# A change to a kernel

A Trainium2 kernel in raw Bass. Each change is traced through the code before it is run; then its result is given, and at the end why.

## The inputs

From the reference program:

~~~python
kernel_name = 'mk_perceiver_d2_seqx_r8_9b854c'
~~~

The reference program's inputs, by name, type and shape:

~~~text
x: float32 [128, 32, 128]
ctx_1024: float32 [128, 257, 128]
mask_1x1xSxS2_fk0: float32 [1, 1, 32, 257]
mask_BxS2_bk0: bool [128, 257]
L0_attn_w_qkv: float32 [128, 3072]
L0_attn_w_out: float32 [1024, 128]
L0_attn_b_out: float32 [128]
L0_ffn_ln1_weight: float32 [128]
L0_ffn_ln1_bias: float32 [128]
L0_ffn_ln2_weight: float32 [128]
L0_ffn_ln2_bias: float32 [128]
L0_ffn_qkv_weight: float32 [192, 128]
L0_ffn_proj_weight: float32 [128, 128]
L0_ffn_router_weight: float32 [128, 8]
L0_ffn_moe_w1: float32 [8, 128, 256]
L0_ffn_moe_w2: float32 [8, 256, 128]
L1_xattn_Wq: float32 [128, 128]
L1_xattn_Wk: float32 [128, 128]
L1_xattn_Wv: float32 [128, 128]
L1_xattn_Wo: float32 [128, 128]
L1_attn_norm_w: float32 [128]
L1_attn_Wq: float32 [128, 1024]
L1_attn_Wkv: float32 [128, 1024]
L1_attn_Wout: float32 [512, 128]
L1_attn_q_gamma: float32 [16, 64]
L1_attn_k_gamma: float32 [8, 64]
L1_ffn_w1s: float32 [128, 512]
L1_ffn_w2s: float32 [128, 512]
L1_ffn_w3s: float32 [512, 128]
L1_ffn_W1: float32 [8, 128, 512]
L1_ffn_W2: float32 [8, 128, 512]
L1_ffn_W3: float32 [8, 512, 128]
L1_ffn_Wg: float32 [128, 8]
~~~

## The kernel

This version passes the check below. Parts that the changes do not touch are left out, as marked.

~~~python
from contextlib import ExitStack
import numpy as np
import concourse.bass as bass
from concourse import mybir
ALU = mybir.AluOpType
ACT = mybir.ActivationFunctionType
F32 = mybir.dt.float32
U8 = mybir.dt.uint8
U32 = mybir.dt.uint32
AX = mybir.AxisListType.X
P = 128
B, S, D = 128, 32, 128
NT = B * S // P
# ... lines 14 to 19 left out
ST = NT + 8
# ... lines 21 to 23 left out
def steps(eng, n, body, ways=2):
    assert (n - 4) % ways == 0
    for t in range(3):
        body(t, t % ways, t == 0, False)
    with eng.Fori(0, (n - 4) // ways) as i:
        for w in range(ways):
            body(ways * i + 3 + w, (3 + w) % ways, False, False)
    body(n - 1, (n - 1) % ways, False, True)
# ... lines 32 to 35 left out
def wait_apart(eng, sem, value):
    wait(eng, sem, value)
    if not isinstance(value, int):
        eng.wait_ge(sem, 1)
def ts(t, w):
    return bass.ds(t * w, w)
# ... lines 42 to 58 left out
def residual_tile(dve, k, t, add, chain, done, late=1):
# ... lines 60 to 94 left out
def stage_ctx_glu(nc, k, x, ident, ctxN, ctx_last, ahead):
    NC, LAST = 2, J - 1
    JF = NC * P
    with ExitStack() as ctx:
        def sb(name, shape, dt=F32):
            return ctx.enter_context(nc.sbuf_tensor("glu_" + name, shape, dt))
        sems, scope = [], ExitStack()
        def sem(name):
            sems.append(scope.enter_context(nc.semaphore("glu_" + name)))
            return sems[-1]
        WAYS = 4
# ... lines 106 to 115 left out
        FIRST = WAYS
        GROUPS = ((0, FIRST), (4, 12), (12, 22), (22, 32))
        dve_waited, pool_waited = sem("dve_waited"), sem("pool_waited")
# ... lines 119 to 128 left out
        turned = sem("x_transposed")
# ... lines 130 to 143 left out
        def _(sp):
            clear_stale(sp, k)
            def load(t, slot):
                sp.dma_start(cN[slot][:, :, :], ctxN[t]).then_inc(landed[slot], 16)
# ... lines 148 to 150 left out
            def load_x(g):
                lo, hi = GROUPS[g]
# ... lines 153 to 183 left out
            def transpose(t, slot):
                pe.wait_ge(normed, t + 1)
                wait(pe, xt_ready, t)
                pe.transpose(pX[:, 0:P], xn[slot % 2][:, :], k.ident[:, :]).then_inc(turned, 1)
# ... lines 188 to 219 left out
            def body(t, slot):
                nxt, second = after(t, slot, 1), after(t, slot, 2)
                if isinstance(t, int) and t == 0:
                    pe.wait_ge(ident_landed, 16)
                    pe.wait_ge(lasts_landed, 16)
                    pe.transpose(pG[:, 0:P], lN[:, :], k.ident[:, :]).then_inc(lasts_turned, 1)
                    for b in range(BT):
                        ctx_transpose(t, slot, b)
                    transpose(t, slot)
                    transpose(*nxt)
                    h(t, slot)
                if nxt:
                    for b in range(BT):
                        ctx_transpose(*nxt, b)
                if not (isinstance(t, int) and t == 0):
                    y(t - 1, (slot - 1) % WAYS)
                g_transpose(t, slot)
                if nxt:
                    h(*nxt)
                if second:
                    transpose(*second)
# ... lines 241 to 260 left out
            def body(t, slot):
                nxt, second = after(t, slot, 1), after(t, slot, 2)
                if isinstance(t, int) and t == 0:
                    act.wait_ge(lasts_turned, 1)
                    act.activation(lT[:, :], pG[:, 0:P], ACT.Copy).then_inc(lasts_copied, 1)
                    ctx_copy(t, slot, 0)
                    ctx_copy(t, slot, 2)
                    copy(t, slot)
                    copy(*nxt)
                    gelu(t, slot)
                if nxt:
                    ctx_copy(*nxt, 0)
                    ctx_copy(*nxt, 2)
                g_copy(t, slot)
                if nxt:
                    gelu(*nxt)
                if second:
                    copy(*second)
# ... lines 279 to 358 left out
            def body(t, slot):
                nxt, fourth = after(t, slot, 1), after(t, slot, FIRST)
                if isinstance(t, int) and t == 0:
                    for n in range(FIRST):
                        deviation(n, n)
                    pool.wait_ge(lasts_copied, 1)
                    put_last(t, slot)
                if nxt:
                    put_last(*nxt)
                if fourth:
                    deviation(*fourth)
# ... lines 370 to 374 left out
def stage_linear_attention(nc, k, w, wo, bo, ahead):
    H, DH = 16, 64
    HALF = 8
    W = HALF * DH
    NC = W // P
    SCALE = DH ** -0.5
    with ExitStack() as ctx:
        def sb(name, shape, dt=F32):
            return ctx.enter_context(nc.sbuf_tensor("lin_" + name, shape, dt))
        sems, scope = [], ExitStack()
        def sem(name):
            sems.append(scope.enter_context(nc.semaphore("lin_" + name)))
            return sems[-1]
# ... lines 388 to 411 left out
        turned = sem("x_transposed")
# ... lines 413 to 420 left out
        x_kept, pool_waited = sem("x_kept"), sem("pool_waited")
# ... lines 422 to 438 left out
        def _(pe):
# ... lines 440 to 454 left out
            def wv_transpose():
                for c in range(2 * NC):
                    pe.transpose(pZ[c // NC][:, c % NC * P:(c % NC + 1) * P],
                                 w[:, 2, c // NC, c % NC * P:(c % NC + 1) * P], k.ident[:, :]).then_inc(wv_turned, 1)
# ... lines 459 to 472 left out
            def a(t, h):
# ... lines 474 to 478 left out
                pe.sem_inc(pe_waited, 1)
# ... lines 480 to 488 left out
            def z(t, slot, h):
# ... lines 490 to 493 left out
                pe.sem_inc(pe_waited, 1)
# ... lines 495 to 508 left out
            def body(t, slot, first, last):
# ... lines 510 to 512 left out
                for h in range(2):
                    before = (t, 0) if h else (t - 1, 1)
# ... lines 515 to 544 left out
        def _(act):
            def x_copy(t, slot):
                act.wait_ge(turned, t + 1)
# ... lines 548 to 572 left out
            def body(t, slot, first, last):
                if first:
                    x_copy(t, slot)
                for h in range(2):
                    u = unit(t, h)
                    before = (t, 0) if h else (t - 1, 1)
# ... lines 579 to 600 left out
        def _(pool):
# ... lines 602 to 605 left out
            def body(t, slot, first, last):
                pool.wait_ge(normed, t + 1)
                pool.tensor_tensor(k.X[:, t, :], k.X[:, t, :], bo[:, :], ALU.add).then_inc(biased, 1)
                wait(pool, z_made, 2 * (t - 1))
                pool.sem_inc(pool_waited, 1)
                pool.tensor_copy(xk[slot][:, :], xn[slot][:, :]).then_inc(x_kept, 1)
                for h in range(2):
                    u = unit(t, h)
                    if h or not first:
                        k_norm(u - 1, 1 - h)
                    pool.wait_ge(qrec, u + 1)
                    wait(pool, qt_made, u - 1)
                    pool.tensor_tensor(qn[h][:, :, :], qs[h][:, :, :], spread(rq[h][:, :], DH),
                                       ALU.mult).then_inc(qnorm, 1)
                if last:
                    k_norm(unit(t, 1), 1)
            steps(pool, NT, body)
        @block.vector
        def _(dve):
            def norm(t, slot):
                wait(dve, turned, t - 1)
# ... lines 627 to 640 left out
            def body(t, slot, first, last):
# ... lines 642 to 674 left out
                if last:
                    k_sum(unit(t, 1), 1)
                    k_recip(unit(t, 1), 1)
                    aggregate(dve, k, added, 2 * NT - 4, 0, NT - 2)
# ... lines 679 to 685 stand in the diff
    CLAMP = 50.0
    SCALE = DH ** -0.5
    V1 = DH + 1
    with ExitStack() as ctx:
        def sb(name, shape, dt=F32):
            return ctx.enter_context(nc.sbuf_tensor("gqa_" + name, shape, dt))
        sems, scope = [], ExitStack()
        def sem(name):
            sems.append(scope.enter_context(nc.semaphore("gqa_" + name)))
            return sems[-1]
# ... lines 696 to 712 left out
        on = [sb(f"o_head{i}", [P, 2, 4, DH]) for i in range(2)]
# ... lines 714 to 722 left out
        normed, turned, xt_ready = sem("x_normed"), sem("x_transposed"), sem("xT_copied")
# ... lines 724 to 727 left out
        s_made, tanhed, exped, masked = sem("scores_made"), sem("tanh_done"), sem("exp_done"), sem("p_masked")
        pv_made, recip, onorm, osum = sem("pv_made"), sem("recip_done"), sem("o_normed"), sem("o_summed")
# ... lines 730 to 737 stand in the diff
            return (t - (n - h + 1) // 2, (h - n) % 2)
        def v_slot(t, h, slot, n):
            return 2 * ((slot + (n - h + 1) // 2) % 2) + (h - n) % 2
        @block.sync
        def _(sp):
            clear_stale(sp, k)
# ... lines 744 to 752 stand in the diff
            def x_transpose(t, slot):
                pe.wait_ge(normed, t + 1)
                pe.transpose(pKV[1][:, 0:P], xn[slot][:, :], k.ident[:, :]).then_inc(turned, 1)
            def q(t, slot, h):
# ... lines 757 to 763 left out
                pe.matmul(pQ[h][:, :], xT[slot][:, :], w_q[:, h, :], start=True, stop=True).then_inc(q_made, 1)
            def kv(t, slot, h, last):
                if h and not last:
                    pe.wait_ge(xt_ready, t + 2)
                pe.matmul(pKV[h][:, :], xT[slot][:, :], w_kv[:, h, :], start=True, stop=True).then_inc(kv_made, 1)
# ... lines 769 to 779 left out
            def scores(t, h):
# ... lines 781 to 784 left out
                pe.sem_inc(pe_waited, 1)
# ... lines 786 to 793 left out
            def pv(t, h, vs, tanhs):
# ... lines 795 to 797 left out
                for part in (1, 0):
                    if part == 0:
                        pe.wait_ge(tanhed, tanhs)
                    pe.sem_inc(pe_waited, 1)
# ... lines 802 to 856 left out
        def _(act):
            def x_copy(t, slot):
                act.wait_ge(turned, t + 1)
                wait(act, kv_made, 2 * (t - 2) + 2)
                act.activation(xT[slot][:, :], pKV[1][:, 0:P], ACT.Copy, scale=nw[:, 0:1]).then_inc(xt_ready, 1)
# ... lines 862 to 911 left out
        def _(pool):
# ... lines 913 to 920 left out
            def p_mask(t, h):
                u = unit(t, h)
                pool.wait_ge(exped, u + 1)
                wait(pool, pv_made, u - 1)
                pool.tensor_tensor(pm[h][:, :, :], ex[h][:, :, :], mask[:, :].unsqueeze(1).broadcast_to([P, H, S]),
# ... lines 926 to 932 stand in the diff
                    pool.wait_ge(const_set, 5)
                for h in range(2):
                    u = unit(t, h)
                    if not first and not (h == 0 and isinstance(t, int) and t < 2):
                        o_sum(*((t - 1, 1 - slot, 0) if h else (t - 2, slot, 1)))
                    pool.wait_ge(smin, u + 1)
                    wait(pool, scaled, 2 * u - 2)
                    pool.tensor_tensor(rn[h][:, :], sm[h][:, :], half_neg[:, :], ALU.pow).then_inc(rnorm, 1)
                    if h or not first:
                        p_mask(*ago(t, h, 1))
                if last:
                    o_sum(t - 1, 1 - slot, 1)
                    p_mask(t, 1)
                    o_sum(t, slot, 0)
                    o_sum(t, slot, 1)
            steps(pool, NT, body)
        @block.vector
        def _(dve):
            def norm(t, slot):
                wait(dve, turned, t - 1)
# ... lines 953 to 971 left out
            def o_norm(t, h):
# ... lines 973 to 977 left out
                dve.tensor_tensor(on[h][:, :, :, :], out_both[:, :, :, 0:DH],
                                  rs[h][:, :, :].unsqueeze(3).broadcast_to([P, 2, 4, DH]), ALU.mult).then_inc(onorm, 1)
# ... lines 980 to 1025 left out
def stage_norm_transpose(nc, k, name, src, rows, wb=None, wr=None, hidden=False):
    with ExitStack() as ctx:
        def sb(nm, shape, dt=F32):
            return ctx.enter_context(nc.sbuf_tensor(f"{name}_{nm}", shape, dt))
        def sem(nm):
            return k.semaphore(f"{name}_{nm}")
        pT, pL = k.bank[0:3], k.bank[3]
        normed, turned, copied = sem("normed"), sem("transposed"), sem("copied")
        rstd = k.MS if hidden else k.RSTD
# ... lines 1035 to 1037 left out
        def _(pe):
            def logits(t):
                pe.wait_ge(copied, t + 1)
                pe.matmul(pL[:, 8 * t:8 * t + 8], k.LT[:, t, :], wr[:, :], start=True, stop=True).then_inc(l_made, 1)
# ... lines 1042 to 1048 stand in the diff
                logits(NT - 2)
                logits(NT - 1)
        @block.scalar
        def _(act):
            for t in range(NT):
                act.wait_ge(turned, t + 1)
                if wb is not None:
                    act.activation(k.LT[:, t, :], pT[t % 3][:, 0:P], ACT.Identity, bias=wb[:, 1:2],
                                   scale=wb[:, 0:1]).then_inc(copied, 1)
                else:
                    act.activation(k.LT[:, t, :], pT[t % 3][:, 0:P], ACT.Copy).then_inc(copied, 1)
# ... lines 1060 to 1066 stand in the diff
                dve.tensor_copy(k.LG[:, :, :], pL[:, 0:8 * NT].rearrange("p (t e) -> p t e", e=8)).then_inc(l_copied, 1)
def stage_batch_attention(nc, k, w_q, w_k, w_v, hdiag, cadd):
    G, QH, HD = 4, 4, 8
# ... lines 1070 to 1072 left out
    with ExitStack() as ctx:
        def sb(name, shape, dt=F32):
            return ctx.enter_context(nc.sbuf_tensor("bat_" + name, shape, dt))
        sems, scope = [], ExitStack()
        def sem(name):
            sems.append(scope.enter_context(nc.semaphore("bat_" + name)))
            return sems[-1]
# ... lines 1080 to 1089 left out
        pS, pT, pO, pF = k.bank[0:4], k.bank[4:6], k.bank[6], k.bank[7]
# ... lines 1091 to 1107 left out
        def _(pe):
# ... lines 1109 to 1128 left out
            def pv(s, slot):
# ... lines 1130 to 1132 left out
                for out, of in ((OC, lambda g, at: va[slot][:, g, at]), (RC, lambda g, at: ones[:, at])):
                    for i in range(QH):
                        at = slice(AT0 - HD * i, AT0 - HD * i + W)
# ... lines 1136 to 1162 left out
        def _(act):
# ... lines 1164 to 1176 left out
            def t_copy(s, slot, g):
                act.wait_ge(t_made, G * s + g + 1)
                wait(act, pv_made, s - 1)
                act.activation(pt[slot][g][:, :], pT[g % 2][:, :], ACT.Copy).then_inc(t_copied, 1)
            def keep_row(t):
                act.activation(k.HID[:, t, :], k.X[:, t, :], ACT.Identity, bias=k.SHIFT[:, ts(t, 1)],
                               scale=k.RSTD[:, ts(t, 1)]).then_inc(kept, 1)
# ... lines 1184 to 1221 left out
            def body(s, slot, first, last):
                if first:
                    stage(s, slot)
                    for i in range(2):
                        pool.memset(va[i][:, :, :], 0.0).then_inc(ones_set, 1)
                    pool.memset(ones[:, :], 0.0).then_inc(ones_set, 1)
                    pool.wait_ge(ones_set, 3)
                    pool.memset(ones[:, AT0:AT0 + HD], 1.0).then_inc(ones_set, 1)
                    pool.tensor_scalar(hscaled[:, :], hdiag[:, :], SCALE, 0.0, ALU.mult, ALU.add).then_inc(scaled, 1)
                    pool.wait_ge(scaled, 1)
                    spread_k(s, slot)
                if not last:
                    stage(s + 1, 1 - slot)
                shift(s, 0)
                shift(s, 1)
                if not last:
                    spread_k(s + 1, 1 - slot)
                shift(s, 2)
                shift(s, 3)
            steps(pool, S, body)
        @block.vector
        def _(dve):
            def largest(s, g):
# ... lines 1245 to 1247 left out
                dve.sem_inc(dve_waited, 1)
# ... lines 1249 to 1256 left out
            def body(s, slot, first, last):
                for g in range(G):
                    largest(s, g)
                if not first:
                    o_norm(s - 1, 1 - slot)
                if last:
                    o_norm(s, slot)
            steps(dve, S, body)
def stage_projection(nc, k, w, wb, wr):
    W = 4
    NG = NT // W
    with ExitStack() as ctx:
        def sb(name, shape, dt=F32):
            return ctx.enter_context(nc.sbuf_tensor("prj_" + name, shape, dt))
        def sem(name):
            return k.semaphore("prj_" + name)
        xr = [sb(f"rows{i}", [P, W, D]) for i in range(2)]
        pY, pT, pL = k.bank[0:4], k.bank[4:6], k.bank[6]
        made, hid_added, stats, aggregated, rooted, rstd_ready = (sem(n) for n in (
            "made", "hidden_added", "stats", "aggregated", "rooted", "rstd_ready"))
        normed, turned, copied, l_made, l_copied, summed = (sem(n) for n in (
# ... lines 1278 to 1284 left out
        def _(pe):
# ... lines 1286 to 1290 left out
            def turn(g):
# ... lines 1292 to 1295 left out
                m.then_inc(turned, 1)
# ... lines 1297 to 1311 left out
        def _(act):
            def root(g):
                act.wait_ge(aggregated, W * g + W)
                act.activation(k.SD[:, span(g)], k.MV[:, span(g), 1], ACT.Sqrt, bias=k.eps[:, 0:1]).then_inc(rooted, 1)
            def copy(g):
                act.wait_ge(turned, g + 1)
# ... lines 1318 to 1325 left out
        def _(dve):
            def add(g):
# ... lines 1328 to 1333 left out
                for t in tiles(g):
                    dve.wait_ge(stats, t + 1)
                    dve.bn_aggr(k.MV[:, t, :], k.BNS[:, t, :]).then_inc(aggregated, 1)
            def norm(g):
# ... lines 1338 to 1340 left out
                wait(dve, turned, g - 1)
# ... lines 1342 to 1352 left out
        def _(pool):
            for g in range(NG):
                pool.wait_ge(hid_added, g + 1)
                pool.tensor_tensor(k.X[:, span(g), :], k.X[:, span(g), :], k.HID[:, span(g), :], ALU.add)\
                    .then_inc(summed, 1)
# ... lines 1358 to 1362 left out
def stage_experts_two(nc, k, low, down, w1, w2):
    E, F = 8, 256
    CAP = -(-(B * S * 2 * 5) // (E * 4))
    NF = F // P
    TB = 4
    NB = NT // TB
    with ExitStack() as ctx:
        def sb(name, shape, dt=F32):
            return ctx.enter_context(nc.sbuf_tensor("moe_" + name, shape, dt))
        sems, scope = [], ExitStack()
        def sem(name):
            sems.append(scope.enter_context(nc.semaphore("moe_" + name)))
            return sems[-1]
# ... lines 1376 to 1381 left out
        WAYS = 4
# ... lines 1383 to 1401 left out
        def _(pe):
# ... lines 1403 to 1407 left out
            def h(b, e):
                n = E * b + e
                wait(pe, gelued, NF * (n - 1))
# ... lines 1411 to 1413 left out
            def y(n, e):
                pe.wait_ge(gelued, NF * n + NF)
# ... lines 1416 to 1423 left out
            def body(b, first, last):
                for e in range(E):
                    h(b, e)
                    if e or not first:
                        y(E * b + e - 1, (e - 1) % E)
                    if first and e == 2:
                        ranks()
                if last:
                    y(E * b + E - 1, E - 1)
            blocks(pe, body)
        @block.scalar
        def _(act):
            def body(b, first, last):
                for e in range(E):
                    n = E * b + e
                    wait(act, y_made, n - 1)
                    for c in range(NF):
                        act.wait_ge(h_made, NF * n + c + 1)
                        act.activation(ge[e % 2][:, c, :], pH[e % 2][c][:, :], ACT.Gelu_apprx_tanh)\
                            .then_inc(gelued, 1)
# ... lines 1444 to 1447 left out
        def _(dve):
# ... lines 1449 to 1486 left out
            def body(b, first, last):
                if last:
                    aggregate(dve, k, stats, TB * b, 0, TB * b)
                for e in range(E):
                    n = E * b + e
                    dve.wait_ge(y_made, n + 1)
                    for i in range(TB):
                        t = b * TB + i
                        if e:
                            dve.wait_ge(added, TB * n - TB + i + 1)
                        dve.scalar_tensor_tensor(out=k.X[:, t, :], in0=pY[e % WAYS][:, i * D:(i + 1) * D],
                                                 scalar=k.COMB[:, t, e:e + 1], in1=k.X[:, t, :],
                                                 op0=ALU.mult, op1=ALU.add).then_inc(added, 1)
                wait_apart(dve, added, TB * (E * b + E))
                for i in range(TB):
                    dve.bn_stats(k.BNS[:, b * TB + i, :], k.X[:, b * TB + i, :]).then_inc(stats, 1)
# ... lines 1503 to 1514 stand in the diff
        def sb(name, shape, dt=F32):
            return ctx.enter_context(nc.sbuf_tensor(name, shape, dt))
        sems, scope = [], ExitStack()
        def sem(name):
            sems.append(scope.enter_context(nc.semaphore("last_" + name)))
            return sems[-1]
# ... lines 1521 to 1524 left out
        need, full = sb("top_tokens_of", [P, E]), sb("top_tiles_compared", [P, E, NT])
        ends = [sb(f"top_ends{i}", [P, E]) for i in range(2)]
# ... lines 1527 to 1533 stand in the diff
        we = [sb(f"slt_w{i}", [P, 2, F]) for i in range(2)]
        yo = [sb(f"slt_y{i}", [P, D]) for i in range(2)]
        pA, pB, pSY, pT = k.bank[0:2], k.bank[2:4], k.bank[4:6], k.bank[4:6]
        pR, pC, pY = k.bank[6], k.bank[7], k.bank[6:8]
        chain, ones_set, sel_ready, ranked, slots_known = (sem(n) for n in (
            "chain", "ones_set", "selected_ready", "ranks_made", "slots_known"))
# ... lines 1540 to 1546 stand in the diff
            "x_transposed", "xT_copied", "weights_picked", "h_made", "tile_gelu_done", "tile_gated", "y_made", "y_copied"))
        ctx.callback(leave_stale, k, sems, scope)
        block = ctx.enter_context(nc.Block())
        @block.sync
        def _(sp):
            def load(t, slot):
                sp.dma_start(xr[slot][:, :], rows[ts(t, P), :]).then_inc(landed[slot], 16)
            clear_stale(sp, k)
# ... lines 1555 to 1564 stand in the diff
                sp.dma_start(rows_of[:, lo:hi, :], k.X[:, lo:hi, :]).then_inc(kept, 16)
            sp.wait_ge(kept, 16 * len(GROUPS))
# ... lines 1567 to 1587 stand in the diff
                n = b * NF + c
                x = k.LT[:, ts(b, TB), :]
# ... lines 1590 to 1592 left out
            def shared_y(b, c):
                pe.wait_ge(gated, b * NF + c + 1)
                if c == 0:
                    wait(pe, added, TB * (b - 1))
                for i in range(TB):
                    m = pe.matmul(pSY[b % 2][:, i * D:(i + 1) * D], sg[c % 2][:, i * P:(i + 1) * P], v3[:, c, :],
                                  start=(c == 0 and i == 0), stop=(c == NF - 1 and i == TB - 1),
                                  skip_group_check=True)
                m.then_inc(sy_made, 1)
            def ranks():
                pe.wait_ge(ones_set, 1)
                pe.wait_ge(sel_ready, 1)
                pe.matmul(pR[:, 0:NT * E], low[:, :], sel[:, :, :], start=True, stop=True)
                pe.matmul(pC[:, 0:NT * E], ones[:, :], sel[:, :, :], start=True, stop=True).then_inc(ranked, 1)
            def transpose(t, slot):
# ... lines 1608 to 1614 stand in the diff
                wait(pe, t_gated, t - 1)
                for half, bank in enumerate((pA, pB)):
                    for c in range(NF):
# ... lines 1618 to 1620 left out
            def y(t, slot):
                e = pe.value_load(k.TE[0:1, ts(t, 1)], min_val=0, max_val=E - 1)
                pe.wait_ge(t_gated, t + 1)
                wait(pe, y_copied, t - 1)
                for c in range(NF):
# ... lines 1626 to 1628 left out
            def body(t, slot, first, last):
                if first:
                    transpose(t, slot)
                if not last:
                    transpose(t + 1, (slot + 1) % WAYS)
                h(t, slot)
                if not first:
                    y(t - 1, (slot - 1) % WAYS)
                if last:
                    y(t, slot)
# ... lines 1639 to 1660 left out
        def _(act):
# ... lines 1662 to 1665 left out
            def x_copy(t, slot):
                act.wait_ge(turned, t + 1)
                wait(act, h_made, 2 * (t - 1))
                act.activation(xT[slot % 2][:, :], pT[slot % 2][:, 0:P], ACT.Copy).then_inc(xt_ready, 1)
            def y_copy(t, slot):
                act.wait_ge(y_made, t + 1)
                half = t // 2 if isinstance(t, int) else (t - slot % 2) // 2
                wait(act, stored[slot % 2], 16 * half)
                act.activation(yo[slot % 2][:, :], pY[slot % 2][:, 0:D], ACT.Copy).then_inc(y_copied, 1)
            def body(t, slot, first, last):
                if first:
                    x_copy(t, slot)
                if not last:
                    x_copy(t + 1, (slot + 1) % WAYS)
                act.wait_ge(h_made, 2 * t + 1)
                wait(act, t_gated, t - 1)
                act.activation(ta[slot % 2][:, :], pA[slot % 2][:, :], ACT.Gelu).then_inc(t_gelued, 1)
                if not first:
                    y_copy(t - 1, (slot - 1) % WAYS)
                if last:
                    y_copy(t, slot)
# ... lines 1687 to 1692 left out
        def _(dve):
# ... lines 1694 to 1698 left out
            def gate(b, c):
                n = b * NF + c
# ... lines 1701 to 1704 left out
            def add(b):
                dve.wait_ge(sy_made, NF * b + NF)
# ... lines 1707 to 1715 stand in the diff
                dve.tensor_copy(we[slot % 2][:, :, :], w12[:, ts(e, 2), :]).then_inc(picked, 1)
            def body(t, slot, first, last):
                if first:
                    dve.wait_ge(slots_known, 1)
                    pick(t, slot)
                if not last:
                    pick(t + 1, (slot + 1) % WAYS)
                dve.wait_ge(t_gelued, t + 1)
                dve.wait_ge(h_made, 2 * t + 2)
                wait(dve, y_made, t - 1)
                dve.tensor_tensor(tg[slot % 2][:, :], ta[slot % 2][:, :], pB[slot % 2][:, :],
                                  ALU.mult).then_inc(t_gated, 1)
            link(dve.tensor_reduce(top[:, :], k.LG[:, :, :], AX, ALU.max))
            first_of(dve, link, tmp[:, :, :], sel[:, :, :], k.LG[:, :, :], top[:, :], down[:, :])
            dve.sem_inc(sel_ready, 1)
# ... lines 1731 to 1733 left out
            ahead = pR[:, 0:NT * E].rearrange("p (t e) -> p t e", e=E)
# ... lines 1735 to 1764 left out
            dve.tensor_copy(k.SLOT[:, :], top[:, :]).then_inc(slots_known, 1)
            gate(0, 3)
            for b in range(1, FIRST):
                for c in range(NF):
# ... lines 1769 to 1772 left out
            steps(dve, ST, body, WAYS)
            for b in range(FIRST, NB):
                for c in range(NF):
# ... lines 1776 to 1784 stand in the diff
    PADDED = 1e9
    with ExitStack() as ctx:
        def sb(name, shape, dt=F32):
            return ctx.enter_context(nc.sbuf_tensor("xat_" + name, shape, dt))
        sems, scope = [], ExitStack()
        def sem(name):
            sems.append(scope.enter_context(nc.semaphore("xat_" + name)))
            return sems[-1]
        wq, wqr, wk, wv, wo, qtab, cosk, sink, hdiag, mask, hrow = preloaded
# ... lines 1794 to 1818 left out
        pS, pK, ring = k.bank[0:4], k.bank[4], k.bank[5:8]
# ... lines 1820 to 1824 left out
        normed, turned, xt_ready = sem("x_normed"), sem("x_transposed"), sem("xT_copied")
# ... lines 1826 to 1835 left out
        dve_waited, pool_waited = sem("dve_waited"), sem("pool_waited")
# ... lines 1837 to 1846 left out
        def _(sp):
            def load(t, slot, first, last):
                wait(sp, kept, t - 1)
                wait(sp, padded, t - 1)
                sp.dma_start(pad[slot][:, :, :], d["xat_pad"][t].partition_broadcast(P)).then_inc(pad_landed[slot], 16)
                wait(sp, v_made, BT * (t - 1))
                wait(sp, ck_ready, t - 1)
                sp.dma_start(cT[slot][:, :, :], d["ctxT"][t]).then_inc(landed[slot], 16)
            steps(sp, NT, load)
            clear_stale(sp, k)
            for dst, src in ahead:
                sp.dma_start(dst, src).then_inc(next_loaded, 16)
            sp.wait_ge(next_loaded, 16 * len(ahead))
        @block.tensor
        def _(pe):
# ... lines 1862 to 1892 left out
            def v(t, slot, j, at):
# ... lines 1894 to 1900 left out
                pe.transpose(dst[:, PC], pl[j % 2][:, :, :], k.ident[:, :]).then_inc(v_made, 1)
            def x_transpose(t, slot, at):
                pe.wait_ge(normed, t + 1)
                pe.transpose(unit_bank(*at)[:, 0:P], xn[slot][:, :], k.ident[:, :]).then_inc(turned, 1)
# ... lines 1905 to 1909 left out
            def y(t, slot, at):
                pe.wait_ge(o_kept, BT * t + BT)
                dst = unit_bank(*at)
                pe.matmul(dst[:, 0:P], os_[slot][:, :, :], wo[:, :], start=True, stop=True).then_inc(y_made, 1)
# ... lines 1914 to 1993 left out
        def _(act):
            def x_copy(t, slot, at):
                act.wait_ge(turned, t + 1)
                wait(act, q_made, t - 1)
                act.activation(xT[slot][:, :], unit_bank(*at)[:, 0:P], ACT.Copy).then_inc(xt_ready, 1)
# ... lines 1999 to 2113 left out
        def _(dve):
            def norm(t, slot):
                wait(dve, turned, t - 1)
# ... lines 2117 to 2129 left out
            def least(t, slot, j, g):
# ... lines 2131 to 2137 left out
                dve.sem_inc(dve_waited, 1)
                dve.tensor_tensor_reduce(sx[j % 2][:, g, :], pS[g][:, 0:J], mb[slot][:, j, :], 1.0, BIG,
                                         ALU.add, ALU.min, mn[j % 2][g][:, 0:1]).then_inc(s_masked, 1)
            def t_copy(t, slot, j, g, at):
# ... lines 2142 to 2144 left out
                dve.tensor_copy(pt[j % 2][g][:, :], unit_bank(*at)[:, 0:NC * P]).then_inc(pd_copied, 1)
# ... lines 2146 to 2159 left out
            def o_scale(t, slot, j, at):
                u = BT * t + j
                dve.wait_ge(o_mixed, u + 1)
                dve.tensor_tensor(om[j % 2][:, :, :], om[j % 2][:, :, :],
                                  unit_bank(*at)[:, RC].rearrange("p (h q) -> p h q", q=S), ALU.mult).then_inc(o_scaled, 1)
# ... lines 2165 to 2173 left out
            def body(t, slot, first, last):
                if first:
                    norm(t, slot)
                    dve.tensor_scalar(nmask[:, :], mask[:, :], -1.0, 0.0, ALU.mult, ALU.add).then_inc(negated, 1)
# ... lines 2178 to 2234 left out
def build(nc, a, out):
    with ExitStack() as ctx:
        k = Core(nc, ctx)
        def sb(name, shape, dt=F32):
            return ctx.enter_context(nc.sbuf_tensor(name, shape, dt))
        k.psum = ctx.enter_context(nc.psum_tensor("bank", [P, 8, 512], F32))
        k.bank = [k.psum[:, i, :] for i in range(8)]
        k.X = sb("X", [P, NT, D])
        k.MV = sb("mean_var", [P, NT, 2])
        k.RSTD = sb("rstd", [P, NT])
# ... lines 2245 to 2249 left out
        k.ident = sb("ident", [P, P])
        k.LG = sb("logits", [P, NT, 8])
        k.COMB = sb("expert_shares", [P, NT, 8])
        gqa = [sb("gqa_w_q", [P, 2, 512]), sb("gqa_w_kv", [P, 2, 512]), sb("gqa_w_out", [P, 4, D]),
               sb("gqa_gamma", [P, 2, 6]), sb("gqa_norm_w", [P, 1]), sb("gqa_causal", [P, S])]
        low, down = sb("earlier_rows", [P, P]), sb("countdown", [P, 8])
        with ExitStack() as early:
            def eb(name, shape):
                return early.enter_context(nc.sbuf_tensor(name, shape, F32))
# ... lines 2259 to 2262 left out
            ln_b, ln_d, router = eb("ln3b_weight_bias", [P, 2]), eb("ln3d_weight_bias", [P, 2]), eb("moe_router", [P, 8])
# ... lines 2264 to 2282 left out
            with ExitStack() as moe:
                k.HID = moe.enter_context(nc.sbuf_tensor("hidden", [P, NT, D], F32))
                k.LT = moe.enter_context(nc.sbuf_tensor("ln_T", [P, NT, P], F32))
                k.AT = moe.enter_context(nc.sbuf_tensor("attn_T", [P, NT, P], F32))
                deviation_phase(nc, k, "ln3", twice=True)
                stage_norm_transpose(nc, k, "ln3b", k.X, k.AT, ln_b, hidden=True)
                stage_batch_attention(nc, k, *bat)
                stage_projection(nc, k, wproj, ln_d, router)
                stage_experts_two(nc, k, low, down, *moe_w)
            deviation_phase(nc, k, "ln4")
            stage_cross_attention(nc, k, a, xat, for_clamped)
# ... lines 2294 to 2311 stand in the diff
                clear_stale(sp, k)
        k.stale_scope.close()
def layouts(i):
    g = {n: np.ascontiguousarray(v) for n, v in i.items()}
    o = {"x": g["x"]}
    o["ident"] = np.eye(P, dtype=np.float32)
    ctx = np.zeros((B, JP, D), np.float32)
# ... lines 2319 to 2324 left out
    row = np.arange(P)
# ... lines 2326 to 2329 left out
    order = [half * 8 + 2 * (2 * (c // 2) + r) + c % 2 for half in range(2) for c in range(4) for r in range(2)]
# ... lines 2331 to 2339 left out
    o["bat_wk"] = np.tile(qkv[:, 32:40], (1, 4, 1)).reshape(P, D).T
    o["bat_wv"] = qkv[:, 40:48].reshape(32, D).T
    o["bat_wproj"] = g["L0_ffn_proj_weight"].T
    o["bat_head_diag"] = ((row[:, None] % 32) // 8 == np.arange(4)[None]).astype(np.float32)
    o["bat_causal"] = np.where(row[:, None] >= row[None], 0.0, -1e30).astype(np.float32)
    o["moe_ln1"] = np.stack([g["L0_ffn_ln1_weight"], g["L0_ffn_ln1_bias"]], 1)
    o["moe_ln2"] = np.stack([g["L0_ffn_ln2_weight"], g["L0_ffn_ln2_bias"]], 1)
    o["moe_router"] = g["L0_ffn_router_weight"]
    o["earlier"] = (row[:, None] < row[None]).astype(np.float32)
    o["countdown"] = np.tile(np.arange(8, 0, -1, dtype=np.float32), (P, 1))
# ... lines 2350 to 2355 stand in the diff
    o["glx_shared1"], o["glx_shared2"] = g["L1_ffn_w1s"][None], g["L1_ffn_w2s"][None]
    o["glx_shared3"] = g["L1_ffn_w3s"].reshape(1, 4, P, D).transpose(0, 2, 1, 3)
    swap = np.arange(P) ^ 1
# ... lines 2359 to 2361 left out
    inv = (1.0 / 10000.0 ** (np.arange(0, 8, 2, dtype=np.float32) / 8)).astype(np.float32)
    angle = np.arange(J, dtype=np.float32)[:, None] * np.concatenate([inv, inv])[None]
    sign = np.where(np.arange(8) % 2, 1.0, -1.0)
    cos, sin = np.tile(np.cos(angle).T, (16, 1)), np.tile((np.sin(angle) * sign).T, (16, 1))
# ... lines 2366 to 2371 left out
    o["xat_mask"] = np.tile(g["mask_1x1xSxS2_fk0"].reshape(S, J), (4, 1))
    o["xat_pad"] = g["mask_BxS2_bk0"].reshape(NT, BT * J)
    return {n: np.ascontiguousarray(v) for n, v in o.items()}
def kernel(**inputs):
# ... lines 2376 to 2379 left out
    arrays, a = {}, {}
    for name, v in layouts(inputs).items():
# ... lines 2382 to 2389 stand in the diff
~~~

## The check

Each version is built for the chip and then run in the instruction-level simulator with its race detector on. The run must end, and the outputs must be finite and agree with the reference within bounds. A version can fail by a data race, a semaphore race, a deadlock, NaN or inf, wrong values, a read of memory that it has not written, or a refusal by the build. The simulator fills memory that was never written with NaN and refuses most reads of bytes that still belong to an earlier tile. The race detector takes semaphore waits and drains, with what follows from them, as order. Queue order serves between TensorE's matmuls and transposes, except in the row-tile case below; on another engine it does not order a compute instruction's write after an earlier compute instruction's read, whatever the distance. It also counts as data races, when nothing orders them, two engines on one PSUM bank and 32-partition quadrant, reads included; two matmuls from different row tiles of one tiling mode into one bank and quadrant; and two Pool instructions in which different Q7 cores both read or both write the same 16 partitions, the cores being counted from each operand's start partition. A wait on an engine's compute instruction covers its earlier compute instructions. Most reads of SBUF or PSUM bytes last written under another tensor's name are refused, padding included.

## Change 1, to the kernel above

~~~diff
--- before.py
+++ after.py
@@ -679,7 +679,7 @@
                     add(t - 1)
                     add(t)
             steps(dve, NT, body)
-def stage_clamped_attention(nc, k, w_q, w_kv, wo, gam, nw, mask, slots, ahead):
+def stage_clamped_attention(nc, k, w_q, w_kv, wo, gam, nw, mask, empty, slots, ahead):
     H, DH = 8, 64
     KH = 4
     NQ, NK = H * DH // P, KH * DH // P
@@ -730,8 +730,7 @@
         ot_made, ot_copied, y_made = sem("o_transposed"), sem("oT_copied"), sem("y_made")
         added = sem("residual_chain")
         pe_waited = sem("pe_waited")
-        zero = sb("zero_rows", [P, D])
-        zero_set, cleared = sem("zero_set"), sem("slots_cleared")
+        cleared = sem("slots_cleared")
         ctx.callback(leave_stale, k, sems, scope)
         block = ctx.enter_context(nc.Block())
         def ago(t, h, n):
@@ -744,9 +743,7 @@
             for dst, src in ahead:
                 sp.dma_start(dst, src).then_inc(next_loaded, 16)
             sp.wait_ge(next_loaded, 16 * len(ahead))
-            sp.wait_ge(zero_set, 1)
-            sp.dma_start(slots.rearrange("(m p) d -> p m d", p=P),
-                         zero[:, :].unsqueeze(1).broadcast_to([P, ST, D])).then_inc(cleared, 16)
+            sp.dma_start(slots, empty).then_inc(cleared, 16)
             sp.wait_ge(cleared, 16)
         @block.tensor
         def _(pe):
@@ -926,7 +923,6 @@
                                    ALU.mult).then_inc(masked, 1)
             def body(t, slot, first, last):
                 if first:
-                    pool.memset(zero[:, :], 0.0).then_inc(zero_set, 1)
                     for i in range(4):
                         pool.memset(va[i][:, :, DH:V1], 1.0).then_inc(const_set, 1)
                     pool.memset(half_neg[:, :], -0.5).then_inc(const_set, 1)
@@ -1042,7 +1038,7 @@
             for t in range(NT):
                 pe.wait_ge(normed, t + 1)
                 wait(pe, copied, t - 2)
-                pe.transpose(pT[t % 3][:, 0:P], rows[:, t, :], k.ident[:, :]).then_inc(turned, 1)
+                pe.transpose(pT[t % 3][:, 0:P], rows[:, t, 0:D], k.ident[:, :]).then_inc(turned, 1)
                 if wr is not None and t >= 2:
                     logits(t - 2)
             if wr is not None:
@@ -1060,7 +1056,7 @@
         @block.vector
         def _(dve):
             for t in range(NT):
-                dve.tensor_scalar(rows[:, t, :], src[:, t, :], k.MV[:, t, 0:1], rstd[:, t:t + 1],
+                dve.tensor_scalar(rows[:, t, 0:D], src[:, t, :], k.MV[:, t, 0:1], rstd[:, t:t + 1],
                                   ALU.subtract, ALU.mult).then_inc(normed, 1)
             if wr is not None:
                 dve.wait_ge(l_made, NT)
@@ -1503,12 +1499,12 @@
                 if last:
                     aggregate(dve, k, stats, NT, TB * b, NT)
             blocks(dve, body)
-def stage_routed_experts(nc, k, low, down, at, shared, w12, w3, rows, results, out):
+def stage_routed_experts(nc, k, low, down, at, shared, w12, w3, tokens, rows, results, out):
     E, F = 8, 512
     NF = F // P
     TB = 4
     NB, FIRST = NT // TB, 6
-    WAYS = 4
+    WAYS = 6
     GROUPS = ((0, 8), (8, 16), (16, 24), (24, 28), (28, 32))
     v1, v2, v3 = shared
     with ExitStack() as ctx:
@@ -1527,7 +1523,8 @@
         past, te = sb("top_tiles_past", [P, ST, E]), sb("top_tile_expert", [P, ST])
         sa = [sb(f"glx_gelu{i}", [P, TB * P]) for i in range(2)]
         sg = [sb(f"glx_gh{i}", [P, TB * P]) for i in range(2)]
-        xr = [sb(f"slt_rows{i}", [P, D]) for i in range(WAYS)]
+        xr = [sb(f"slt_rows{i}", [P, D + 1]) for i in range(WAYS)]
+        res = sb("results_by_token", [P, NT, D])
         xT = [sb(f"slt_xT{i}", [P, P]) for i in range(2)]
         ta = [sb(f"slt_gelu{i}", [P, F]) for i in range(2)]
         tg = [sb(f"slt_gh_T{i}", [P, F]) for i in range(2)]
@@ -1540,7 +1537,8 @@
         a_made, b_made, gelued, gated, sy_made, added = (sem(n) for n in (
             "a_made", "b_made", "gelu_done", "gated", "shared_y_made", "shared_added"))
         scattered, summed, kept = sem("rows_scattered"), sem("results_added"), sem("out_stored")
-        gathered = [sem(f"gathered{g}") for g in range(len(GROUPS))]
+        numbered, pool_waited = sem("rows_numbered"), sem("pool_waited")
+        gathered = [sem(f"results_landed{g}") for g in range(len(GROUPS))]
         landed = [sem(f"rows_landed{i}") for i in range(WAYS)]
         stored = [sem(f"y_stored{i}") for i in range(2)]
         turned, xt_ready, picked, h_made, t_gelued, t_gated, y_made, y_copied = (sem(n) for n in (
@@ -1555,10 +1553,21 @@
             sp.wait_ge(scattered, 16 * NT)
             for t in range(WAYS):
                 load(t, t)
-            with sp.Fori(0, ST // WAYS - 1) as i:
+            def again(before, t, w, stores):
+                sp.wait_ge(turned, before + 1)
+                sp.wait_ge(stored[w % 2], stores)
+                load(t, w)
+            TURNS = ST // WAYS - 1
+            with sp.Fori(0, TURNS) as i:
                 for w in range(WAYS):
-                    sp.wait_ge(turned, WAYS * i + w + 1)
-                    load(WAYS * i + w + WAYS, w)
+                    again(WAYS * i + w, WAYS * i + w + WAYS, w, 16 * (WAYS // 2 * i + w // 2 + 1))
+            for t in range(WAYS * (TURNS + 1), ST):
+                again(t - WAYS, t, t % WAYS, 16 * ((t - WAYS) // 2 + 1))
+            for w in range(2):
+                sp.wait_ge(stored[w], 8 * ST)
+            of_tokens = results[0:NT * P, :].rearrange("(p t) d -> p t d", t=NT)
+            for g, (lo, hi) in enumerate(GROUPS):
+                sp.dma_start(res[:, lo:hi, :], of_tokens[:, lo:hi, :]).then_inc(gathered[g], 16)
             rows_of = out.rearrange("(t b) s h -> (b s) t h", b=BT)
             for g, (lo, hi) in enumerate(GROUPS):
                 sp.wait_ge(summed, g + 1)
@@ -1567,21 +1576,18 @@
         @block.gpsimd
         def _(pool):
             pool.memset(ones[:, :], 1.0).then_inc(ones_set, 1)
+            pool.tensor_copy(k.XN[:, :, D:D + 1].bitcast(U32), tokens[:, :].unsqueeze(2)).then_inc(numbered, 1)
+            pool.wait_ge(numbered, 1)
             pool.wait_ge(slots_known, 1)
             for t in range(NT):
                 pool.indirect_dma_start(rows, bass.IndirectOffsetOnAxis(k.SLOT[:, t:t + 1], 0), k.XN[:, t, :],
                                         None).then_inc(scattered, 16)
-            pool.wait_ge(scattered, 16 * NT)
-            with pool.Fori(0, ST // 2) as i:
-                for w in range(2):
-                    wait_apart(pool, y_copied, 2 * i + w + 1)
-                    pool.dma_start(results[ts(2 * i + w, P), :], yo[w][:, :]).then_inc(stored[w], 16)
-            pool.wait_ge(stored[0], 8 * ST)
-            pool.wait_ge(stored[1], 8 * ST)
-            for g, (lo, hi) in enumerate(GROUPS):
-                for t in range(lo, hi):
-                    pool.indirect_dma_start(k.XN[:, t, :], None, results,
-                                            bass.IndirectOffsetOnAxis(k.SLOT[:, t:t + 1], 0)).then_inc(gathered[g], 16)
+            def body(t, slot, first, last):
+                pool.wait_ge(y_copied, t + 1)
+                pool.sem_inc(pool_waited, 1)
+                pool.indirect_dma_start(results, bass.IndirectOffsetOnAxis(xr[slot][:, D:D + 1].bitcast(U32), 0),
+                                        yo[slot % 2][:, :], None).then_inc(stored[slot % 2], 16)
+            steps(pool, ST, body, WAYS)
         @block.tensor
         def _(pe):
             def ab(b, c):
@@ -1608,7 +1614,7 @@
                 pe.wait_ge(landed[slot], 16 * (t // WAYS + 1) if isinstance(t, int) else
                            16 * ((t - slot) // WAYS + 1))
                 wait(pe, xt_ready, t - 1)
-                pe.transpose(pT[slot % 2][:, 0:P], xr[slot][:, :], k.ident[:, :]).then_inc(turned, 1)
+                pe.transpose(pT[slot % 2][:, 0:P], xr[slot][:, 0:D], k.ident[:, :]).then_inc(turned, 1)
             def h(t, slot):
                 pe.wait_ge(xt_ready, t + 1)
                 pe.wait_ge(picked, t + 1)
@@ -1707,9 +1713,9 @@
                 dve.tensor_tensor(k.X[:, ts(b, TB), :], k.X[:, ts(b, TB), :],
                                   pSY[b % 2][:, :].rearrange("p (i d) -> p i d", d=D), ALU.add).then_inc(added, TB)
             def sum_results(g, lo, hi):
-                dve.wait_ge(gathered[g], 16 * (hi - lo))
+                dve.wait_ge(gathered[g], 16)
                 dve.wait_ge(added, hi)
-                dve.tensor_tensor(k.X[:, lo:hi, :], k.X[:, lo:hi, :], k.XN[:, lo:hi, :], ALU.add).then_inc(summed, 1)
+                dve.tensor_tensor(k.X[:, lo:hi, :], k.X[:, lo:hi, :], res[:, lo:hi, :], ALU.add).then_inc(summed, 1)
             def pick(t, slot):
                 e = dve.value_load(k.TE[0:1, ts(t, 1)], min_val=0, max_val=E - 1)
                 wait(dve, h_made, 2 * (t - 1))
@@ -1776,9 +1782,10 @@
                     gate(b, c)
                     if c == 1 and b > FIRST:
                         add(b - 1)
+                    if b == NB - 1:
+                        sum_results(c, *GROUPS[c])
             add(NB - 1)
-            for g, (lo, hi) in enumerate(GROUPS):
-                sum_results(g, lo, hi)
+            sum_results(NF, *GROUPS[NF])
 def stage_cross_attention(nc, k, d, preloaded, ahead):
     G, QH, HD = 4, 4, 8
     NC, LAST = 2, J - 1
@@ -2294,18 +2301,19 @@
         k.SLOT = sb("slot_of_token", [P, NT], U32)
         k.TE = sb("expert_of_tile", [P, ST], U32)
         counts, router = sb("counts", [P, ST]), sb("glx_router", [P, 8])
+        tokens = sb("token_numbers", [P, NT], U32)
         w12, w3 = sb("expert_w12", [P, 16, 512]), sb("expert_w3", [P, 8 * 512])
         shared = [sb("shared_w1", [P, 512]), sb("shared_w2", [P, 512]), sb("shared_w3", [P, 4, D])]
-        for_last = [(counts[:, :], a["counts"]), (router[:, :], a["glx_router"]),
+        for_last = [(counts[:, :], a["counts"]), (tokens[:, :], a["token_numbers"]), (router[:, :], a["glx_router"]),
                     (shared[0][:, :], a["glx_shared1"][0]), (shared[1][:, :], a["glx_shared2"][0]),
                     (shared[2][:, :, :], a["glx_shared3"][0]),
                     (w12[:, :, :], a["glx_w12"]), (w3[:, :], a["glx_w3"])]
         deviation_phase(nc, k, "ln5", rms=True)
-        stage_clamped_attention(nc, k, *gqa, a["slot_rows"], for_last)
-        k.LT, k.XN = sb("ln6_T", [P, NT, P]), sb("rows_normed", [P, NT, D])
+        stage_clamped_attention(nc, k, *gqa, a["empty_rows"], a["slot_rows"], for_last)
+        k.LT, k.XN = sb("ln6_T", [P, NT, P]), sb("rows_normed", [P, NT, D + 1])
         deviation_phase(nc, k, "ln6")
         stage_norm_transpose(nc, k, "ln6a", k.X, k.XN, wr=router)
-        stage_routed_experts(nc, k, low, down, counts, shared, w12, w3, a["slot_rows"], a["slot_results"], out)
+        stage_routed_experts(nc, k, low, down, counts, shared, w12, w3, tokens, a["slot_rows"], a["token_results"], out)
         with nc.Block() as block:
             @block.sync
             def _(sp):
@@ -2350,6 +2358,10 @@
     o["moe_w1"] = g["L0_ffn_moe_w1"].transpose(1, 0, 2)
     o["moe_w2"] = g["L0_ffn_moe_w2"].reshape(8, 2, P, D).transpose(2, 0, 1, 3)
     o["counts"] = np.tile(np.arange(ST, dtype=np.float32), (P, 1))
+    o["token_numbers"] = (row[:, None] * NT + np.arange(NT)[None]).astype(np.uint32)
+    empty = np.zeros((ST * P, D + 1), np.float32)
+    empty.view(np.uint32)[:, D] = NT * P + np.arange(ST * P)
+    o["empty_rows"] = empty
     o["glx_router"] = g["L1_ffn_Wg"]
     o["glx_w12"] = np.stack([g["L1_ffn_W1"], g["L1_ffn_W2"]], 1).transpose(2, 0, 1, 3).reshape(P, 16, 512)
     o["glx_w3"] = g["L1_ffn_W3"].reshape(8, 4, P, D).transpose(2, 0, 1, 3).reshape(P, -1)
@@ -2382,8 +2394,8 @@
         arrays[f"in_{name}"] = v
         a[name] = nc.dram_tensor(f"in_{name}", v.shape, _mybir.dt.from_np(v.dtype), kind="ExternalInput").ap()
     out = nc.dram_tensor("out_0", (B, S, D), F32, kind="ExternalOutput").ap()
-    for name in ("slot_rows", "slot_results"):
-        a[name] = nc.dram_tensor(name, (ST * P, D), F32, kind="Internal").ap()
+    for name, shape in (("slot_rows", (ST * P, D + 1)), ("token_results", (NT * P + ST * P, D))):
+        a[name] = nc.dram_tensor(name, shape, F32, kind="Internal").ap()
     build(nc, a, out)
     r = _run(nc, [arrays], core_ids=[0])
     return r.results[0]["out_0"]
~~~

### Trace

1. Hunks in order.
- Clamped attention: gains argument `empty`. `zero`, `zero_set`, the Pool memset and SP's wait on it go. `slots` is now filled by a DRAM-to-DRAM DMA from `empty`, on `cleared`.
- `stage_norm_transpose`: the transpose and `tensor_scalar` use `rows[:, t, 0:D]`.
- Routed experts: gains argument `tokens`; `WAYS` 4 to 6; `xr` becomes [P, 129]; new `res` [P, 32, 128]; new semaphores `numbered` and `pool_waited`; `gathered` is renamed.
- SP: new `again`, which adds a wait on `stored`; a tail loop; final `stored` waits; five loads of `res`.
- Pool: copies token numbers into column D of `k.XN`; drops `wait_ge(scattered, ...)`, the plain stores and the gathers; scatters `yo` into `results` by `xr[slot][:, D]`, driven by `steps(pool, ST, body, WAYS)`.
- PE: the transpose reads `xr[slot][:, 0:D]`.
- DVE: `sum_results` waits for `gathered[g] >= 16` and reads `res`; four of its calls move into the block `b == NB - 1`.
- `build`, `layouts`, `kernel`: `tokens`; `k.XN` [P, 32, 129]; `token_numbers`; `empty_rows`; `slot_rows` (5120, 129); `token_results` (9216, 128).

2. Does `steps` accept six ways? NT = 32 and ST = 40. The assert gives (40 − 4) % 6 = 0. The peeled trips are t = 0, 1, 2. `Fori(0, 6)` runs t = 6i + 3 + w with slot (3 + w) % 6, reaching t = 38, and t = 39 has slot 3. So slot = t % 6 throughout and, six being even, slot % 2 = t % 2. PE's `landed` wait `16 * ((t - slot) // 6 + 1)` is 16 at t = 3, 64 at t = 21 and 112 at t = 38. These equal the number of loads into each slot. `y_copy` computes `half = (t - slot % 2) // 2`, which is still t // 2.

3. SP loop by hand. TURNS = 40 // 6 − 1 = 5.
- i = 0, w = 0: before = 0, loads tile 6, waits `turned >= 1` and `stored[0] >= 16`.
- i = 0, w = 1: waits `stored[1] >= 16`, the scatter of tile 1.
- i = 2, w = 3: before = 15, stores = 16·(6 + 1 + 1) = 128. Tile 15 is the eighth odd tile, so 128 matches.
- i = 4, w = 5: before = 29, loads tile 35, stores = 16·15 = 240, which is 16·(29 // 2 + 1).
- Tail t = 36..39: before = 30..33, stores 256, 256, 272, 272, slots 0..3.

All 40 tiles are loaded, and both readers of the old `xr[slot]` (transpose and scatter offsets) have completed before the reload.

4. Can different increments meet a `stored` wait? The scatter of tile t + 2 follows `y_copied >= t + 3`. ACT's `y_copy(t + 2)` first waits `stored[slot % 2] >= 16 * half`, the full completion of scatter t. So only one scatter per semaphore is in flight, and each multiple of 16 has a single meaning. The final wait of 8·40 = 320 equals 20 scatters × 16.

5. Does the longer chain deadlock? Load(t + 6) needs scatter t, which needs `y_copy(t)`. ACT issues that in body t + 1, after `x_copy(t + 2)`, which needs PE's transpose of tile t + 2 and so only load t + 2. PE's `y(t)` sits in body t + 1 after the same transpose. Six slots leave three spare, and no cycle forms among these lines.

6. The new Pool scatter.
- It reads `xr[slot][:, D]`, written by SP's load. The order runs `landed` → PE transpose → `turned` → `x_copy` → `h` → gate → `y` → `y_made` → `y_copy` → `y_copied` → Pool's wait. Every link is a semaphore wait.
- The removed `pool.wait_ge(scattered, ...)` guarded `k.XN` against the gathers, which are gone. SP still has `sp.wait_ge(scattered, 16 * NT)` before the first load.
- Are the indices unique, as the Trainium skill ("DMA: Bandwidth & Descriptors") requires within one indirect scatter? Filled rows carry p·32 + t < 4096. Empty rows carry 4096 + row, at most 9215 < 9216. They are unique within and across scatters.
- Scatters on `stored[0]` and `stored[1]` may overlap in time, and their destination rows are disjoint by these indices.

7. Who writes column D first?
- `empty_rows` fills all 129 columns of `slot_rows`, and SP waits `cleared >= 16` in its stage.
- `tokens` lands through `for_last`, with the wait on `next_loaded`.
- Pool copies U32 to a U32 view starting at partition 0 on both operands, in SBUF only, at byte offset 512, which is 4-aligned. `pool.wait_ge(numbered, 1)` precedes the scatters that read `k.XN[:, t, :]`.
- Columns 0:D come from ln6a, and the ln6a transpose never reads column D.
- The integer patterns up to 9215 are subnormal floats and never NaN, and only DMAs move them afterwards.
- For ln3b, `k.AT[:, t, 0:D]` is the whole row since P = D.

8. Loads of `res`. Token (p, t) lands at row p·32 + t, and `"(p t) d -> p t d"` with t = 32 returns it to `res[p, t]`, matching `k.X[p, t]`. Each token has one slot in `k.SLOT`, so all 4096 rows are written; the lines computing the slots are left out. The loads follow both `stored >= 320` waits. There is one DMA per `gathered[g]`, so 16 is the full count.

9. Moved `sum_results`. At b = 7, `add(6)` runs at c = 1, before that trip's `sum_results`.
- c = 0 needs `added >= 8`.
- c = 1 needs 16.
- c = 2 needs 24.
- c = 3 needs 28, and `add(6)` brings the count to 4·7 = 28.
- `sum_results(4, 28, 32)` follows `add(7)` and needs 32.

This presumes adds 0..5 were issued earlier. Those lines are partly left out; the printed `b > FIRST` shows that `add(5)` is issued outside this loop, and `add(7)` reaching 32 needs it there. `gathered` depends only on the tile loop, which DVE has finished issuing. `y(39)` in PE's last body needs `t_gated` 40, already issued. The sum is ordered after the add on the same rows by the `added` wait. `summed` counts 1..5 in group order, as SP's stores expect.

10. SBUF space. Growth per partition is `res` 16384 B, `xr` 6·516 − 4·512 = 1048 B, `k.XN` 128 B and `tokens` 128 B, about 17.3 KiB. Printed tiles live in this stage, in KiB:
- X 16, `gqa` about 10.2, `ident` and `low` 1, LG and COMB 2
- `w12` 32, `w3` 16, shared 6
- LT 16, XN 16.1
- `sa` and `sg` 8, `ta` and `tg` 8, `we` 8, `xr` 3, `xT` and `yo` 2, `past` 1.3, `full` 1, `res` 16

The sum is near 163 KiB, against about 208 KiB usable per the Trainium skill ("SBUF — State Buffer"). Some small allocations are left out, and about 45 KiB remain for them.

11. Weighing. The counts, semaphore values and indices agree on every trip run, and no certain fault was found. The riskiest new access is the scatter's read of `xr[slot][:, D:D + 1]` against SP's reload of that slot, closed by `sp.wait_ge(stored[w % 2], stores)`. Next come the overlapping scatters into `results`, kept apart only by their disjoint indices. The forecast is a pass.

Verdict before the run: it passes the check (chance of passing: 66 in 100).

### Result

The version passed the check. It also gave the right result on a Trainium2 chip.

## Why change 1 passed

A near version failed with a data race:

~~~text
RaceCondition: Single-core race (core 0)
WRITE(token_results) without proper synchronization with prior op WRITE(token_results) that updates last_y_stored1 to 288, but this WRITE only waited on last_y_stored1 >= 272 since its last clear or decrement (32 increments before that are not counted). Both are SDMA packets (numbered per (queue, engine) ring, over the whole run, in the order their producers registered them): prior is packet #67 on SWDGE queue 0 (qPoolDynamic) engine 8; current is packet #68 on SWDGE queue 0 (qPoolDynamic) engine 8: same ring (engine 8), but no packet from #67 up to (not including) #68 carries DMB or WB, and a [cut]
[cut]
~~~

From that version to this one (the hunks that bear on the fault; 3 others are left out):

~~~diff
--- before.py
+++ after.py
@@ -742,11 +741,8 @@
         def _(sp):
             clear_stale(sp, k)
-            sp.dma_start(zero[:, :], empty).then_inc(empty_landed, 16)
             for dst, src in ahead:
                 sp.dma_start(dst, src).then_inc(next_loaded, 16)
             sp.wait_ge(next_loaded, 16 * len(ahead))
-            sp.wait_ge(empty_landed, 16)
-            sp.dma_start(slots.rearrange("(m p) d -> p m d", p=P),
-                         zero[:, :].unsqueeze(1).broadcast_to([P, ST, D + 1])).then_inc(cleared, 16)
+            sp.dma_start(slots, empty).then_inc(cleared, 16)
             sp.wait_ge(cleared, 16)
         @block.tensor
@@ -2363,6 +2360,6 @@
     o["counts"] = np.tile(np.arange(ST, dtype=np.float32), (P, 1))
     o["token_numbers"] = (row[:, None] * NT + np.arange(NT)[None]).astype(np.uint32)
-    empty = np.zeros((P, D + 1), np.float32)
-    empty.view(np.uint32)[:, D] = NT * P + row
+    empty = np.zeros((ST * P, D + 1), np.float32)
+    empty.view(np.uint32)[:, D] = NT * P + np.arange(ST * P)
     o["empty_rows"] = empty
     o["glx_router"] = g["L1_ffn_Wg"]
@@ -2398,5 +2395,5 @@
         a[name] = nc.dram_tensor(f"in_{name}", v.shape, _mybir.dt.from_np(v.dtype), kind="ExternalInput").ap()
     out = nc.dram_tensor("out_0", (B, S, D), F32, kind="ExternalOutput").ap()
-    for name, shape in (("slot_rows", (ST * P, D + 1)), ("token_results", (NT * P + P, D))):
+    for name, shape in (("slot_rows", (ST * P, D + 1)), ("token_results", (NT * P + ST * P, D))):
         a[name] = nc.dram_tensor(name, shape, F32, kind="Internal").ap()
     build(nc, a, out)
~~~

The weakest place is the new Pool scatter into `results`. Scatter t is ordered after scatter t − 2 through `wait(act, stored[slot % 2], 16 * half)`, but nothing orders it after scatter t − 1, which counts on the other `stored` semaphore. Neighbouring scatters are safe only if their destination rows are disjoint. `empty.view(np.uint32)[:, D] = NT * P + np.arange(ST * P)` secures that: tokens use rows 0 to 4095, and each of the 5120 slot rows has its own spare row, 4096 to 9215, inside `(NT * P + ST * P, D)`.

The near version wrote `NT * P + row` and broadcast it over all 40 tiles, so unfilled slots shared 128 spare rows. Its message shows two writes to `token_results`: the earlier raises `last_y_stored1` to 288, the later had waited only for 272. By count these are likely tiles 35 and 36: 35 is the 18th odd tile (18·16 = 288), and the chain before scatter 36 includes `y_copy(35)`, which waits for 16·17 = 272.

The rule is in the message, and the Trainium skill ("DMA: Bandwidth & Descriptors") agrees: writes on one ring with no barrier between their packets are not ordered, and the order a kernel author has is a completion wait. On a chip that clash would likely have touched only spare rows, which `results[0:NT * P, :]` never reads (not run).

The trace in hindsight. Step 6 decided it: indices unique within and across scatters, so overlapping scatters on `stored[0]` and `stored[1]` hit disjoint rows. Step 11 ranked this second, behind the reload of `xr[slot]`; the near run failed at this place. Step 8 (one slot per token), step 9 (adds 0..5 issued earlier) and step 10 (unprinted allocations) rested on left-out lines; the pass settles all three for these inputs. Step 7's order between stages also rested on unprinted lines and held.

To carry over. When a gather is replaced by indirect scatters that alternate between two completion semaphores, check that destination indices are disjoint across neighbouring scatters, padding rows included, and that the destination is sized for the largest index.
